# A change to a kernel

A Trainium2 kernel in raw Bass. Each change is traced through the code before it is run; then its result is given, and at the end why.

## The inputs

The reference program's inputs, by name, type and shape:

~~~text
L0_attn_x: float32 [1, 2048, 512]
L0_attn_w_qkv: float32 [512, 1536]
L0_attn_w_out: float32 [512, 512]
L0_attn_q_gain: float32 [16]
L0_ffn_gate_w: float32 [512, 8]
L0_ffn_w_gate: float32 [8, 512, 352]
L0_ffn_w_up: float32 [8, 512, 352]
L0_ffn_w_down: float32 [8, 352, 512]
L0_ffn_sw_gate: float32 [512, 704]
L0_ffn_sw_up: float32 [512, 704]
L0_ffn_sw_down: float32 [704, 512]
~~~

## The kernel

This version passes the check below. Parts that the changes do not touch are left out, as marked.

~~~python
from contextlib import ExitStack
import numpy as np
import concourse.bass as bass
import concourse.mybir as mybir
F32 = mybir.dt.float32
F32R = mybir.dt.float32r
BF16 = mybir.dt.bfloat16
I32 = mybir.dt.int32
U32 = mybir.dt.uint32
ALU = mybir.AluOpType
ACT = mybir.ActivationFunctionType
AX = mybir.AxisListType.X
P = 128
T, D = 2048, 512
NT, KC = T // P, D // P
HEADS, HD = 16, 32
HG = 4
NG = HEADS // HG
CH = 512
NC, TPC = T // CH, CH // P
E, TOPK, FH, FS = 8, 2, 352, 704
MAX_TILES = TOPK * T // P + E - 1
# ... lines 23 to 26 left out
STEP_AT = [0, 4, 12, 24, 40]
# ... lines 28 to 61 left out
def direct_of(g):
    return DIRECT_LAST if isinstance(g, int) and g == NG - 1 else DIRECT
# ... lines 64 to 66 left out
    at, at_first = table
# ... lines 68 to 88 left out
def build(nc, x, x_across, w_qkv, w_out, q_gain, gate_w, w_gate, w_up, w_down, sw_gate, sw_up, sw_down,
          rope_cos, rope_sin, numbers, out):
    with ExitStack() as ctx:
# ... lines 92 to 95 left out
        def at(name, offset, shape, dt):
            size = int(np.prod(shape[1:])) * (2 if dt == BF16 else 4)
            assert BASE + offset + size <= TOP, (name, offset, size)
            return nc.alloc_sbuf_tensor_at(name, shape, dt, offset=BASE + offset)
# ... lines 100 to 109 left out
        qk_even = at("qk_even", 176128, [P, 2, TPC, HG, HD], F32)
        qk_odd = at("qk_odd", 192512, [P, 2, TPC, HG, HD], F32)
        qk = [qk_even, qk_odd]
        squares = at("squares", 180224, [P, 2, TPC, HG, HD], F32)
        squares_third = at("squares_third", 69632, [P, 2, TPC, HG, HD], F32)
        squares_second = at("squares_second", 196608, [P, 2, TPC, HG, HD], F32)
        rope_prod = at("rope_prod", 207360, [P, 2, 2, TPC, HG // 2, HD // 2], F32)
        wqkv_raw = at("wqkv_raw", 129024, [P, KC, 3 * P], F32)
        turned_h = at("turned_h", 184320, [P, 2, CH], F32R)
        turned_l = at("turned_l", 188416, [P, 2, CH], F32R)
        y_norm = at("y_norm", 196608, [P, 2, CH], F32)
        inv_sum = at("inv_sum", 200704, [P, CH], F32)
        cos = at("cos", 202752, [P, NC, TPC, HD // 2], F32)
        sin = at("sin", 204800, [P, NC, TPC, HD // 2], F32)
        ident = at("ident", 209408, [P, P], F32)
        ident_b = at("ident_b", 206848, [P, P], BF16)
        mask_b = at("mask_b", 207104, [P, P], BF16)
        ones = at("ones", 209920, [P, HD], F32)
        gain = at("gain", 210048, [P, HEADS], F32)
        gain_abs = at("gain_abs", 210112, [P, HEADS], F32)
        shift = at("shift", 210176, [P, HEADS // 2], F32)
        sq_sum = at("sq_sum", 210208, [P, 2, TPC, HG], F32)
        inv_norm = at("inv_norm", 210464, [P, 2, TPC, HG], F32)
        newton = at("newton", 210592, [P, 2, TPC, HG], F32)
        shift_now = at("shift_now", 212128, [P, 2], F32)
        inv_col = at("inv_col", 210720, [P, CH // 32], F32)
        scores = ctx.enter_context(nc.psum_tensor("scores", [P, 2, 2, CH], F32))
        bank = [ctx.enter_context(nc.psum_tensor(f"bank{n}", [P, CH], F32)) for n in range(4)]
        y_ps, sums_ps, qkv_ps, turn_ps = bank
        y_dram = nc.dram_tensor("y_scratch", [NG, P, T], F32, kind="Internal").ap()
        turn_dram = nc.dram_tensor("turn_scratch", [NC, 2, 2, P, CH], F32, kind="Internal").ap()
        consts_ready, mask_filled = sem("consts_ready"), sem("mask_filled")
        tables_loaded = sem("tables_loaded")
        shift_steps, shift_copied = sem("shift_steps"), sem("shift_copied")
        x_loaded = [sem(f"x_loaded{n}") for n in range(len(X_UNITS))]
        xT_high, xT_low = sem("xT_high"), sem("xT_low")
        w_loaded, w_high, w_low = sem("w_loaded"), sem("w_high"), sem("w_low")
        qkv_done, qkv_copied = sem("qkv_done"), sem("qkv_copied")
        norm_steps, inv_normed, sums_inverted = sem("norm_steps"), sem("inv_normed"), sem("sums_inverted")
        normed = sem("normed")
        q_products, k_products, q_roped, k_roped = sem("q_products"), sem("k_products"), sem("q_roped"), sem("k_roped")
        turned, turn_high, turn_low = sem("turned"), sem("turn_high"), sem("turn_low")
        turn_stored = [sem(f"turn_stored{n}") for n in range(2)]
        q_stacked, k_stacked = sem("q_stacked"), sem("k_stacked")
        scores_ready, exp_done, pv_done = sem("scores_ready"), sem("exp_done"), sem("pv_done")
        masked, triangle_made = sem("masked"), sem("triangle_made")
        sum_dve, sum_pool = sem("sum_dve"), sem("sum_pool")
        sums_done, sums_read = sem("sums_done"), sem("sums_read")
        y_copied, y_ready = sem("y_copied"), sem("y_ready")
        y_stored = [sem(f"y_stored{n}") for n in range(2)]
        x1T_h = at("x1T_h", 0, [P, KC, T], F32R)
        x1T_l = at("x1T_l", 32768, [P, KC, T], F32R)
        x1 = at("x1", 65536, [P, NT, D], F32)
        x_res = at("x_res", 193536, [P, 4, D], F32)
        rows = at("rows", 106496, [P, 4, D], F32)
        y_raw = at("y_raw", 114688, [P, 4, NG, P], F32)
        wo_l = at("wo_l", 122880, [P, NG, D], F32R)
        gw_raw = at("gw_raw", 131072, [P, KC, E], F32)
        gw_split = at("gw_split", 131200, [P, KC, 2 * E], F32R)
        part = at("part", 201728, [2 * E, 2, CH], F32)
        wo_raw = at("wo_raw", 176128, [P, NG, D], F32)
        wo_h = at("wo_h", 185344, [P, NG, D], F32R)
        y_h = at("y_h", 98304, [P, 2, NG, P], F32R)
        y_l = at("y_l", 102400, [P, 2, NG, P], F32R)
        y_first = [at(f"y_first{n}", 8192 * (n // 2) + 4096 + 2048 * (n % 2), [P, NG, P], F32) for n in range(TPC)]
        x_first = [at(f"x_first{n}", 16384 + 8192 * (n // 2) + 4096 + 2048 * (n % 2), [P, D], F32) for n in range(TPC)]
        GATE, UP, DOWN = 0, 2 * KC * FH, 4 * KC * FH
        SLOT = 4 * KC * FH + 6 * D
        FIRST_H, SECOND_H = 2 * P + P // 2, 3 * P
        MIXED = P // 2
        GATE_0, UP_0, MIX_0, DOWN_0 = 0, 4 * KC * P, 8 * KC * P, 10 * KC * P
        GATE_1, UP_1, DOWN_1 = 0, 2 * KC * SECOND_H, 4 * KC * SECOND_H
        ffn_w = at("ffn_w", 98304, [P, 2, SLOT], F32R)
        spill = at("spill", 203776, [P, D], F32R)
        raw = at("raw", 167936, [P, SLOT // 2], F32)
        silu = at("silu", 185344, [P, 2, CH], F32)
        hid_h = at("hid_h", 189440, [P, 3, CH], F32R)
        hid_l = at("hid_l", 195584, [P, 3, CH], F32R)
        stage = at("stage", 201728, [P, 2, D], F32)
        R0 = 179200
        logits = at("logits", R0, [P, NT, E], F32)
        shares = at("shares", R0 + 512, [P, NT, E], F32)
        top_values = at("top_values", R0 + 1024, [P, NT, E], F32)
        top_index = at("top_index", R0 + 1536, [P, NT, E], U32)
        ended = at("ended", R0, [P, MAX_TILES, E - 1], F32)
        chosen = at("chosen", R0 + 2048, [P, TOPK, NT, E], F32)
        place = at("place", R0 + 3072, [P, NT, E], F32)
        earlier_b = at("earlier_b", R0 + 3584, [P, NT + 1, E], BF16)
        same_b = at("same_b", R0 + 3872, [P, E], BF16)
        scan = at("scan", R0 + 3904, [P, 4, E + 4], F32)
        placed = at("placed", R0 + 4096, [P, TOPK, NT, E], F32)
        totals_b = at("totals_b", R0 + 5888, [P, P], BF16)
        product = at("product", R0 + 5120, [P, NT, E], F32)
        chosen_b = at("chosen_b", R0 + 5632, [P, NT, E], BF16)
        row_max = at("row_max", 205824, [P, NT], F32)
        row_sum = at("row_sum", 205888, [P, NT], F32)
        top_float = at("top_float", 205952, [P, NT, TOPK], F32)
        place_float = at("place_float", 206080, [P, TOPK, NT], F32)
        tiles_int = at("tiles_int", 206208, [P, E], I32)
        tiles_of = at("tiles_of", 206240, [P, E], F32)
        tile_start = at("tile_start", 206336, [P, E], F32)
        tile_expert = at("tile_expert", 206368, [P, MAX_TILES], F32)
        weight = at("weight", 206528, [P, TOPK, NT], F32)
        x_tile = [at("x_tile0", 201728, [P, D], F32), at("x_tile1", 199424, [P, D], F32)]
        x_second = at("x_second", 203776, [P, D], F32)
        xt_h = at("xt_h", 185344, [P, KC, P], F32R)
        xt_l = at("xt_l", 187392, [P, KC, P], F32R)
        xt_second_h = at("xt_second_h", 189440, [P, KC, P], F32R)
        xt_second_l = at("xt_second_l", 191488, [P, KC, P], F32R)
        silu_t = at("silu_t", 193536, [P, FH], F32)
        hidden = at("hidden", 194944, [P, FH], F32)
        ht_h = at("ht_h", 196352, [P, 3, P], F32R)
        ht_l = at("ht_l", 197888, [P, 3, P], F32R)
        y_tile = at("y_tile", 189440, [P, 2, D], F32)
        extra = at("extra", 133120, [P, 4, TOPK, D], F32)
        stats = at("stats", 207360, [P, TPC, 6], F32)
        moments = at("moments", 207456, [P, TPC, 2], F32)
        var_eps = at("var_eps", 207488, [P, TPC], F32)
        rstd = at("rstd", 207616, [P, 2, TPC], F32)
        mean_over = at("mean_over", 207648, [P, 2, TPC], F32)
        ln_work = at("ln_work", 207552, [P, TPC], F32)
        minus_half = at("minus_half", 207680, [P, 1], F32)
        last_var = at("last_var", 207712, [P, TPC], F32)
        last_rstd = at("last_rstd", 207744, [P, TPC], F32)
        last_over = at("last_over", 207776, [P, TPC], F32)
        place_int = at("place_int", 210784, [P, TOPK, NT], I32)
        tile_slot = at("tile_slot", 210912, [P, MAX_TILES], I32)
        tile_needs = at("tile_needs", 211072, [P, MAX_TILES], I32)
        tile_numbers = at("tile_numbers", 211392, [P, MAX_TILES], F32)
        tri_b = at("tri_b", 211584, [P, P], BF16)
        ones_b = at("ones_b", 211840, [P, P], BF16)
        start_int = at("start_int", 212096, [P, E], I32)
        zeros = at("zeros", 212160, [P, P], F32)
        HC = [(0, P), (P, P), (2 * P, FH - 2 * P)]
        xs_dram = nc.dram_tensor("x_sorted", [MAX_TILES * P, D], F32, kind="Internal").ap()
        ys_dram = nc.dram_tensor("y_sorted", [MAX_TILES * P, D], F32, kind="Internal").ap()
        half_dram = nc.dram_tensor("first_half", [T, D], F32, kind="Internal").ap()
        lot0_high, lot0_low, ln_ready = sem("lot0_high"), sem("lot0_low"), sem("ln_ready")
        wo_loaded, wo_high, wo_low = sem("wo_loaded"), sem("wo_high"), sem("wo_low")
        y_loaded = [sem(f"y_loaded{n}") for n in range(4)]
        x_row_loaded = [sem(f"x_row_loaded{n}") for n in range(8)]
        y_high, y_low = sem("y_high"), sem("y_low")
        projected, res_added, ln_steps, x1_ready = sem("projected"), sem("res_added"), sem("ln_steps"), sem("x1_ready")
        x1_turned, x1T_high, x1T_low = sem("x1_turned"), sem("x1T_high"), sem("x1T_low")
        part_done, part_copied = sem("part_done"), sem("part_copied")
        logits_done, router_steps, router_exp, tables_made = sem("logits_done"), sem("router_steps"), sem("router_exp"), sem("tables_made")
        earlier_made, totalled, counted = sem("earlier_made"), sem("totalled"), sem("counted")
        ffn_loaded = [sem(f"ffn_loaded{n}") for n in range(3)]
        ffn_high, ffn_low = sem("ffn_high"), sem("ffn_low")
# ... lines 259 to 266 left out
        xs_turned, xt_high, xt_low = sem("xs_turned"), sem("xt_high"), sem("xt_low")
        tile_gated, tile_upped, tile_silu, tile_hidden = sem("tile_gated"), sem("tile_upped"), sem("tile_silu"), sem("tile_hidden")
# ... lines 269 to 288 left out
        gate_tile, up_tile, xt_ps, ht_ps, out_tile = scores[:, 0, 0], scores[:, 0, 1], scores[:, 1, 0], scores[:, 1, 1], bank[0]
        LOTS = E + 2
        PIECES = 3
        RAW_AT = [0, KC * FH, 2 * KC * FH]
        def slot_of(lot):
            return (lot + 1) % 2
        def weights_of(lot):
            if 0 < lot < LOTS - 1:
# ... lines 297 to 299 left out
        def raw_at(lot, piece):
            return (0, SECOND_H * KC, RAW_AT[2])[piece] if lot == LOTS - 1 else RAW_AT[piece]
        def areas_of(lot, piece):
            slot, start = slot_of(lot), raw_at(lot, piece)
            if lot == 0 and piece < 2:
                rows_ = raw[:, start:start + KC * FIRST_H].rearrange("p (k n) -> p k n", k=KC)
                full = [ffn_w[:, slot, f:f + 2 * KC * P].rearrange("p (k n) -> p k n", k=KC)
                        for f in ((GATE_0, UP_0)[piece] + low * 2 * KC * P for low in range(2))]
                mixed = [ffn_w[:, slot, f:f + KC * P].rearrange("p (k n) -> p k n", k=KC)[:, :, MIXED * piece:MIXED * (piece + 1)]
                         for f in (MIX_0 + low * KC * P for low in range(2))]
                return [(rows_[:, :, 0:2 * P], full), (rows_[:, :, 2 * P:FIRST_H], mixed)]
            if lot == 0:
                return [(raw[p0:p1, start + a:start + b], [ffn_w[p0:p1, slot, DOWN_0 + low * 3 * D + a:DOWN_0 + low * 3 * D + b] for low in range(2)])
                        for p0, p1, a, b in ((0, P, 0, 2 * D), (MIXED, P, 2 * D, 3 * D))]
            if lot == LOTS - 1 and piece < 2:
                n, first = KC * SECOND_H, (GATE_1, UP_1)[piece]
                return [(raw[:, start:start + n], [ffn_w[:, slot, first + low * n:first + (low + 1) * n] for low in range(2)])]
            if lot == LOTS - 1:
                return [(raw[:, start:start + 2 * D], [ffn_w[:, slot, DOWN_1 + low * 3 * D:DOWN_1 + low * 3 * D + 2 * D] for low in range(2)]),
                        (raw[:, start + 2 * D:start + 3 * D], [ffn_w[:, slot, DOWN_1 + 2 * D:DOWN_1 + 3 * D], spill[:]])]
            first = (GATE, UP, DOWN)[piece]
            n = KC * FH if piece < 2 else 3 * D
            r, full = FH - 2 * P, 2 * D
# ... lines 323 to 326 left out
            return [(raw[0:p, start + a:start + b],
                     [ffn_w[0:p, slot, first + low * n + a:first + low * n + b] for low in range(2)]) for p, a, b in cuts]
        def shared_chunks(half):
            return [(0, P), (0, P), (MIXED, P)] if half == 0 else [(0, P)] * 3
        def stationary(half, slot, which, low, k, hc):
            if half == 0 and hc == 2:
                first = MIX_0 + (low * KC + k) * P
            elif half == 0:
                first = (GATE_0, UP_0)[which] + (low * KC + k) * 2 * P + hc * P
            else:
                first = (GATE_1, UP_1)[which] + (low * KC + k) * SECOND_H + hc * P
            return ffn_w[:, slot, first:first + P]
        def shared_down(half, slot, low, hc):
            p0, p1 = shared_chunks(half)[hc]
            if half == 1 and (low, hc) == (1, 2):
                return spill[:]
            first = (DOWN_0, DOWN_1)[half] + (low * 3 + hc) * D
            return ffn_w[p0:p1, slot, first:first + D]
# ... lines 345 to 348 left out
        def load_piece(sp, lot, piece):
            if lot == 1:
                sp.wait_ge(lot0_low, piece + 1)
            if 1 < lot < LOTS - 1:
                sp.wait_ge(ffn_low, PIECES * (lot - 2) + piece + 1)
            if lot == LOTS - 1:
                sp.wait_ge(ffn_low, PIECES * (lot - 2) + (2, 3, 5)[piece])
# ... lines 356 to 359 left out
            else:
                sp.dma_start(to[:, 0:2 * D].rearrange("p (k n) -> p k n", k=2), src[0:2 * P].rearrange("(k p) n -> p k n", p=P)).then_inc(ffn_loaded[piece], 16)
                p0 = MIXED if lot == 0 else 0
                sp.dma_start(to[p0:p0 + src.shape[0] - 2 * P, 2 * D:3 * D], src[2 * P:]).then_inc(ffn_loaded[piece], 16)
        def tail_sync(sp):
            for n in range(2):
                sp.wait_ge(y_stored[n], 16 * NC * NG // 2)
            sp.wait_ge(y_ready, NC * NG)
            for t in range(TPC, 2 * TPC):
                load_x_row(sp, t)
            for t in range(2 * TPC, NT):
                if t >= TPC + 8:
                    sp.wait_ge(x1_ready, t - 7)
                load_x_row(sp, t)
                if t == 2 * TPC:
                    sp.wait_ge(sums_done, len(ADDING) * NG)
                    sp.wait_ge(wo_low, NG + 1)
                    for piece in range(PIECES):
                        load_piece(sp, 0, piece)
                sp.wait_ge(y_low, t - 3)
                sp.wait_ge(y_high, t - 3)
                load_y(sp, t)
            for piece in range(2):
                load_piece(sp, 1, piece)
            def store_half(t):
                sp.wait_ge(down_read, t + 1)
                sp.dma_start(half_dram[t * P:(t + 1) * P, :], stage[:, t % 2]).then_inc(half_stored[t % 2], 16)
            for t in range(TPC):
                store_half(t)
            for t in range(TPC, 2 * TPC):
                store_half(t)
            sp.wait_ge(router_steps, R_STEPS)
            load_piece(sp, 1, 2)
            wait_scattered(sp, SCATTER_ORDER[-1])
            for piece in range(PIECES):
                load_piece(sp, 2, piece)
            for n in range(2):
                sp.wait_ge(half_stored[n], 16 * STASHED // 2)
            sp.wait_ge(xs_first_loaded[1], 16 * KC)
            for c in range(STASHED // TPC):
                wait_scattered(sp, c)
                for t in range(TPC * c, TPC * (c + 1)):
                    sp.dma_start(x1[:, t], half_dram[t * P:(t + 1) * P, :]).then_inc(half_loaded, 16)
            for lot in range(3, LOTS):
                for piece in range(PIECES):
                    load_piece(sp, lot, piece)
            for t in list(range(NT - TPC)) + [NT - 2, NT - TPC, NT - 1]:
                if t <= NT - TPC:
                    sp.wait_ge(out_ready, t + 1)
                else:
                    sp.wait_ge(last_ready, t + 3 - NT)
                sp.dma_start(out_rows[t * P:(t + 1) * P, :], x1[:, t]).then_inc(out_stored, 16)
            sp.wait_ge(out_stored, 16 * NT)
        def tail_tensor(pe):
            pe.wait_ge(wo_high, NG + 1)
            pe.wait_ge(wo_low, NG + 1)
            for t in range(NT):
                pe.wait_ge(y_high, t + 1)
                pe.wait_ge(y_low, t + 1)
                if t >= 4:
                    pe.wait_ge(res_added, t - 3)
                for m, (ys, ws) in enumerate(((y_h, wo_h), (y_l, wo_h), (y_h, wo_l))):
                    for g in range(NG):
                        mm = nc.tensor.matmul(z_ps[t % 4], ys[:, t % 2, g, :], ws[:, g, :],
                                              start=(m == 0 and g == 0), stop=(m == 2 and g == NG - 1))
                mm.then_inc(projected, 1)
                if t >= TURN_LAG:
                    pe_turn_x1(pe, t - TURN_LAG)
                if t in PARTS_AT:
                    pe_parts(pe, PARTS_AT.index(t))
                if t - 1 in PARTS_AT:
                    pe_logits(pe, PARTS_AT.index(t - 1))
            for s in range(NT - TURN_LAG, NT - TPC):
                pe_turn_x1(pe, s)
# ... lines 434 to 440 stand in the diff
                step(engine, j, (j + 1) // 2, j % 2)
            pairs = (MAX_TILES - 7) // 2
            with engine.Fori(0, pairs) as pair:
                for odd in range(2):
                    step(engine, 2 * pair + (3 + odd), pair + 2, 1 - odd)
            for j in range(3 + 2 * pairs, MAX_TILES + 1):
                step(engine, j, (j + 1) // 2, j % 2)
        def is_tile(j):
            return not isinstance(j, int) or j < MAX_TILES
        def has_last(j):
# ... lines 451 to 499 stand in the diff
            return (xt_second_h, xt_second_l) if isinstance(i, int) and i == 1 else (xt_h, xt_l)
        def tile_product(to, slot, first, j):
            high, low_part = xt_of(j)
            for m, (xs, low) in enumerate(((high, 0), (low_part, 0), (high, 1))):
                for k in range(KC):
                    mm = nc.tensor.matmul(to[:, 0:FH], xs[:, k, :], moving(slot, first + (low * KC + k) * FH, FH),
                                          start=(m == 0 and k == 0), stop=(m == 2 and k == KC - 1))
            return mm
        def pe_turn_x1(pe, s):
            pe.wait_ge(x1_ready, s + 1)
            if s >= 2:
                pe.wait_ge(x1T_low, s - 1)
            for k in range(KC):
                mm = nc.tensor.transpose(x1T_ps[s % 2][:, k * P:(k + 1) * P], x1[:, s, k * P:(k + 1) * P], ident[:])
            mm.then_inc(x1_turned, 1)
        def pe_parts(pe, c):
            pe.wait_ge(x1T_high, TPC * (c + 1))
            pe.wait_ge(x1T_low, TPC * (c + 1))
            if c:
                pe.wait_ge(part_copied, c)
            for m, xs in enumerate((x1T_h, x1T_l)):
                for k in range(KC):
                    mm = nc.tensor.matmul(part_ps[0:2 * E, :], gw_split[:, k, :], xs[:, k, c * CH:(c + 1) * CH],
                                          start=(m == 0 and k == 0), stop=(m == 1 and k == KC - 1))
            mm.then_inc(part_done, 1)
        def pe_logits(pe, c):
            pe.wait_ge(part_copied, c + 1)
            for tt in range(TPC):
                t = TPC * c + tt
                mm = nc.tensor.transpose(logits_ps[:, 2 * E * t:2 * E * (t + 1)], part[:, c % 2, tt * P:(tt + 1) * P], ident[0:2 * E, 0:2 * E])
            mm.then_inc(logits_done, 1)
        def act_copy_parts(act, c):
            act.wait_ge(part_done, c + 1)
            if c >= 2:
# ... lines 534 to 540 stand in the diff
            if half == 0:
                pe.wait_ge(lot0_low, PIECES)
            for c in range(NC + 1):
                for hc, (p0, p1) in enumerate(shared_chunks(half)):
                    b = half * NC + c
                    if c < NC:
                        n = b * 3 + hc
                        if n >= 2:
                            pe.wait_ge(product_done, n - 1)
                        for which in range(1 if p0 else 2):
                            if half == 1 and c == 0 and hc == 0:
                                pe.wait_ge(ffn_low, PIECES * (lot - 1) + which + 1)
                            for m, (xs, low) in enumerate(((x1T_h, 0), (x1T_l, 0), (x1T_h, 1))):
                                for k in range(KC):
                                    mm = nc.tensor.matmul(scores[:, which, n % 2, :], stationary(half, slot, which, low, k, hc),
                                                          xs[:, k, c * CH:(c + 1) * CH],
                                                          start=(m == 0 and k == 0), stop=(m == 2 and k == KC - 1))
                            mm.then_inc(gated, 2 if p0 else 1)
                            if half == 0 and n == 2 and which == 0:
                                pe_parts(pe, 3)
                            if half == 1 and c == 0 and hc == 0 and which == 0:
                                pe_tile_down(pe, MAX_TILES)
                        if half == 0 and n == 0:
                            pe_parts(pe, 2)
                        if half == 0 and n < 2:
                            for s in range(NT - TPC + 2 * n, NT - TPC + 2 * n + 2):
                                pe_turn_x1(pe, s)
                        if half == 0 and 1 <= n < 3:
                            pe_logits(pe, n + 1)
                    if half == 1 and hc == 0 and c == 1:
                        pe.wait_ge(tile_copied, MAX_TILES)
                        pe.wait_ge(ffn_low, PIECES * lot)
                    if hc == 0 and 0 < c < NC:
                        for tt in range(TPC):
                            pe_shared_down(pe, half, slot, c - 1, tt, range(3))
                            if half == 0 and NC * (c - 1) + tt == TOTALS_AFTER:
                                pe_totals(pe)
                            if half == 0 and NC * (c - 1) + tt == COUNT_AFTER:
                                pe_count(pe)
                    if hc == 0 and c == NC:
                        for tt in range(2):
                            pe_shared_down(pe, half, slot, c - 1, tt, range(2))
                        for tt in range(2):
                            pe_shared_down(pe, half, slot, c - 1, tt, range(2, 3))
                        for tt in range(2, TPC):
                            pe_shared_down(pe, half, slot, c - 1, tt, range(3))
        def pe_shared_down(pe, half, slot, c, tt, parts):
            b = half * NC + c
            n = NC * b + tt
            if parts[0] == 0 and n >= 2:
                pe.wait_ge(down_read, n - 1)
            pe.wait_ge(hid_high, 3 * b + parts[-1] + 1)
            pe.wait_ge(hid_low, 3 * b + parts[-1] + 1)
            for k in parts:
                k0, k1 = shared_chunks(half)[k]
                for m, (hs, low) in enumerate(((hid_h, 0), (hid_l, 0), (hid_h, 1))):
                    mm = nc.tensor.matmul(bank[n % 2][:], hs[k0:k1, k, tt * P:(tt + 1) * P], shared_down(half, slot, low, k),
                                          start=(m == 0 and k == 0), stop=(m == 2 and k == 2))
            if parts[-1] == 2:
                mm.then_inc(down_done, 1)
        def pe_totals(pe):
            pe.wait_ge(router_steps, CHOSEN_STEPS)
            pe.wait_ge(tables_made, 1)
            nc.tensor.matmul(counts_ps[:, TOTALS:TOTALS + P], chosen_b[:].rearrange("p t e -> p (t e)"), ones_b[:],
                             start=True, stop=True).then_inc(totalled, 1)
        def pe_count(pe):
            pe.wait_ge(router_steps, TOTAL_STEPS)
            pe.wait_ge(earlier_made, 1)
            nc.tensor.matmul(counts_ps[:, 0:(NT + 1) * E], totals_b[:], earlier_b[:].rearrange("p t e -> p (t e)"), start=True, stop=False)
            nc.tensor.matmul(counts_ps[:, 0:NT * E], tri_b[:], chosen_b[:].rearrange("p t e -> p (t e)"), start=False, stop=True).then_inc(counted, 1)
# ... lines 611 to 617 left out
        def tail_scalar(act):
            for t in range(NT + 2):
# ... lines 620 to 624 left out
                if t in LOT0_HIGH_AT:
# ... lines 626 to 629 left out
                    for src, (high, low) in areas_of(0, piece):
# ... lines 631 to 638 left out
            each_tile(act, act_tile)
# ... lines 640 to 646 left out
        def load_x_tile(engine, to, first_row, landed):
            for q in range(KC):
                engine.dma_start(to[HD * q:HD * (q + 1)].rearrange("b (r n) -> b r n", r=KC),
                                 xs_dram[bass.ds(first_row, P), P * q:P * (q + 1)].rearrange("(r b) n -> b r n", b=HD)).then_inc(landed, 16)
        def act_split_x(act, i, odd):
            act.wait_ge(xs_turned, i + 1)
            if not isinstance(i, int) or i > 1:
                act.wait_ge(tile_upped, i)
            elif i:
# ... lines 656 to 658 left out
            nc.scalar.copy(by_token(xt_of(i)[0][:]), by_block(xt_ps)).then_inc(xt_high, 1)
            if not isinstance(i, int) or i + 2 < MAX_TILES:
                load_x_tile(act, x_tile[odd], (i + 2) * P, xs_loaded[odd])
        def act_tile(act, j, half, odd):
            if is_tile(j):
                act.wait_ge(tile_gated, j + 1)
                if has_last(j):
                    act.wait_ge(tile_hidden, j)
                nc.scalar.activation(silu_t[:], gate_tile[:, 0:FH], ACT.Silu).then_inc(tile_silu, 1)
            if has_last(j):
                act.wait_ge(hid_turned, j)
                if not isinstance(j, int) or j > 1:
                    act.wait_ge(tile_done, j)
                nc.scalar.copy(ht_h[:, 0:2], ht_ps[:, 0:2 * P].rearrange("p (k n) -> p k n", k=2))
                nc.scalar.copy(ht_h[0:FH - 2 * P, 2], ht_ps[0:FH - 2 * P, 2 * P:3 * P]).then_inc(ht_high, 1)
            if has_next(j):
                act_split_x(act, j + 1, 1 - odd)
            if has_last(j):
                act.wait_ge(tile_done, j + 1)
                if not isinstance(j, int) or j > 2:
                    act.wait_ge(ys_stored[1 - odd], 16 * half - 16)
                nc.scalar.copy(y_tile[:, 1 - odd], out_tile[:]).then_inc(tile_copied, 1)
                act.wait_ge(tile_copied, j)
                act.dma_start(ys_dram[bass.ds((j - 1) * P, P), :], y_tile[:, 1 - odd]).then_inc(ys_stored[1 - odd], 16)
# ... lines 683 to 690 left out
        def act_shared(act, half):
            for c in range(NC):
                b = half * NC + c
                for hc, (p0, p1) in enumerate(shared_chunks(half)):
# ... lines 695 to 698 left out
                    if half == 1 and n == 3 * NC:
                        act.wait_ge(ht_low, MAX_TILES)
                        for i in range(2):
                            act.wait_ge(ys_stored[i], 16 * ((MAX_TILES + 1 - i) // 2))
# ... lines 703 to 719 left out
                    if half == 0 and n == ROUTER_AT[0]:
                        act.wait_ge(router_steps, 6)
# ... lines 722 to 756 left out
        def tail_vector(dve):
            for t in range(NT + 2):
# ... lines 759 to 772 left out
                if t in LOT0_LOW_AT:
                    piece = LOT0_LOW_AT.index(t)
                    dve.wait_ge(lot0_high, piece + 1)
                    for src, (high, low) in areas_of(0, piece):
                        last = nc.vector.tensor_tensor(low, src, high.bitcast(F32), ALU.subtract)
                    last.then_inc(lot0_low, 1)
            dve_shared(dve, 0)
            each_tile(dve, dve_tile)
            dve_shared(dve, 1)
            first = slice(0, TPC - 1)
            dve.wait_ge(last_powered, 1)
            nc.vector.scalar_tensor_tensor(last_over[:, first], moments[:, first, 0], -1.0, last_rstd[:, first], ALU.mult, ALU.mult).then_inc(last_steps, 1)
# ... lines 785 to 820 left out
        def dve_turn_x(dve, i, half, odd):
            second = isinstance(i, int) and i == 1
            if isinstance(i, int) and i < 2:
                dve.wait_ge(xs_first_loaded[i], 16 * KC)
            else:
                dve.wait_ge(xs_loaded[odd], 16 * KC * half)
            if not isinstance(i, int) or i:
                dve.wait_ge(xt_low, i)
            else:
                dve.wait_ge(product_done, 3 * NC)
            nc.vector.transpose(xt_ps, (x_second if second else x_tile[odd])[:]).then_inc(xs_turned, 1)
        def dve_split_x(dve, i):
            dve.wait_ge(xt_high, i + 1)
            high, low = xt_of(i)
            nc.vector.tensor_tensor(by_token(low[:]), by_block(xt_ps), by_token(high[:].bitcast(F32)),
                                    ALU.subtract).then_inc(xt_low, 1)
        def dve_tile(dve, j, half, odd):
            if has_last(j):
# ... lines 839 to 841 left out
                nc.vector.tensor_tensor(ht_l[0:FH - 2 * P, 2], ht_ps[0:FH - 2 * P, 2 * P:3 * P],
                                        ht_h[0:FH - 2 * P, 2].bitcast(F32), ALU.subtract).then_inc(ht_low, 1)
            first = isinstance(j, int) and j == 0
            if has_next(j):
                dve_turn_x(dve, j + 1, half, 1 - odd)
            if first:
                dve_split_x(dve, 1)
            if is_tile(j):
                dve.wait_ge(tile_silu, j + 1)
                dve.wait_ge(tile_upped, j + 1)
                if has_last(j):
                    dve.wait_ge(hid_turned, j)
                nc.vector.tensor_tensor(hidden[:], silu_t[:], up_tile[:, 0:FH], ALU.mult).then_inc(tile_hidden, 1)
            if has_next(j) and not first:
# ... lines 856 to 952 left out
        R_STEPS = 40
        step = [0]
        def done(inst):
            inst.then_inc(router_steps, 1)
            step[0] += 1
            nc.vector.wait_ge(router_steps, step[0])
        def router(dve, part):
# ... lines 960 to 973 left out
            elif part == 1:
# ... lines 975 to 984 left out
            elif part == 2:
# ... lines 986 to 999 left out
            elif part == 3:
# ... lines 1001 to 1005 left out
            elif part == 4:
# ... lines 1007 to 1010 left out
            elif part == 5:
                done(ve.tensor_scalar(tile_start[:], scan[:, 3, 3:E + 3], 1.0, None, ALU.add))
                done(ve.tensor_copy(start_int[:], tile_start[:]))
                shape = [P, MAX_TILES, E - 1]
# ... lines 1015 to 1017 left out
            else:
                done(ve.tensor_copy(tile_slot[:], tile_expert[:]))
                done(ve.tensor_scalar(tile_slot[:], tile_slot[:], 1, None, ALU.bitwise_and))
                done(ve.tensor_scalar(tile_expert[:], tile_expert[:], 1.0, float(PIECES), ALU.add, ALU.mult))
                done(ve.tensor_copy(tile_needs[:], tile_expert[:]))
                assert step[0] == R_STEPS, step[0]
        def split_piece(pool, lot, piece):
            m = PIECES * (lot - 1) + piece
            pool.wait_ge(ffn_loaded[piece], (16 if piece < 2 else 32) * (lot + 1))
            if lot == LOTS - 1 and piece == 2:
                pool.wait_ge(half_stored[1], 16 * STASHED // 2)
            areas = areas_of(lot, piece)
            for src, (high, low) in areas:
# ... lines 1031 to 1034 left out
            for src, (high, low) in areas:
                last = nc.gpsimd.tensor_tensor(low, src, high.bitcast(F32), ALU.subtract)
            last.then_inc(ffn_low, 1)
        def pool_split_wo(pool, piece):
# ... lines 1039 to 1042 left out
            if piece < NG:
                raw_part, high, low = wo_raw[:, piece], wo_h[:, piece], wo_l[:, piece]
                one = ones[:, 0:1].broadcast_to([P, D])
            else:
                raw_part, high, low = gw_raw[:], gw_split[:, :, 0:E], gw_split[:, :, E:2 * E]
# ... lines 1048 to 1050 left out
            nc.gpsimd.tensor_tensor(low, raw_part, high.bitcast(F32), ALU.subtract).then_inc(wo_low, 1)
        def tail_gpsimd(pool):
# ... lines 1053 to 1059 left out
            pool.wait_ge(router_steps, 4)
            nc.gpsimd.affine_select(out=earlier_b[:], in_=same_b[:].unsqueeze(1).broadcast_to([P, NT + 1, E]), compare_op=ALU.is_gt, fill=0.0,
                                    base=0, pattern=[[E, NT + 1], [0, E]], channel_multiplier=-1).then_inc(earlier_made, 1)
            pool.wait_ge(router_steps, CHOSEN_STEPS)
            for piece in range(2):
                split_piece(pool, 1, piece)
            pool.wait_ge(router_steps, PLACE_STEPS)
            pool.wait_ge(zero_filled, 16 * MAX_TILES)
            sent = 0
            for c in SCATTER_ORDER:
                for t in range(TPC * c, TPC * (c + 1)):
                    for k in range(TOPK):
# ... lines 1072 to 1074 left out
                        nc.gpsimd.indirect_dma_start(out=xs_dram, out_offset=bass.IndirectOffsetOnAxis(ap=place_int[:, k, t:t + 1], axis=0),
# ... lines 1076 to 1083 left out
            pool.wait_ge(router_steps, R_STEPS)
            pool.wait_ge(down_done, NT)
            for lot in range(2, LOTS):
                if lot >= 3:
                    pool.wait_ge(tile_done, pool.value_load(start_int[0:1, lot - 2:lot - 1], min_val=1, max_val=MAX_TILES + 1))
                for piece in range(PIECES):
                    split_piece(pool, lot, piece)
            pool.wait_ge(tile_done, MAX_TILES + 1)
            for i in range(2):
                pool.wait_ge(ys_stored[i], 16 * ((MAX_TILES + 1 - i) // 2))
            for t in range(NT):
# ... lines 1095 to 1099 left out
                for k in range(TOPK):
                    nc.gpsimd.indirect_dma_start(out=extra[:, t % 4, k], out_offset=None, in_=ys_dram,
                                                 in_offset=bass.IndirectOffsetOnAxis(ap=place_int[:, k, t:t + 1], axis=0)).then_inc(gathered[t % 4], 16)
# ... lines 1103 to 1107 left out
        def later(g):
            return not isinstance(g, int) or g > 0
        def sums_before(g, i):
            return len(ADDING) * g + ADDING.index(i)
        def has_following(g):
            return not isinstance(g, int) or g + 1 < NG
# ... lines 1114 to 1130 left out
        def _(sp):
# ... lines 1132 to 1140 left out
            sp.dma_start(tile_numbers[:], numbers.rearrange("(a h) -> a h", a=1).broadcast_to([P, MAX_TILES])).then_inc(numbers_loaded, 16)
            def fill_zeros(part):
# ... lines 1143 to 1145 left out
                sp.dma_start(rows.rearrange("r d -> (r d)").rearrange("(p m n) -> p m n", p=P, n=P),
                             zeros[:].unsqueeze(1).broadcast_to([P, D // P, P])).then_inc(zero_filled, 16)
# ... lines 1148 to 1212 left out
        def pe_project(g, c, tt):
# ... lines 1214 to 1218 left out
            elif n >= 3:
# ... lines 1220 to 1224 left out
            for m, (xs, ws) in enumerate(((xT_h, wqkv_h), (xT_l, wqkv_h), (xT_h, wqkv_l))):
                if tt == 0 and c == 0 and m == 2:
                    nc.tensor.wait_ge(w_low, g + 1)
                for k in range(KC):
                    mm = nc.tensor.matmul(qkv_bank(n)[:, 0:3 * P], xs[:, k, tok], ws[:, k, :],
                                          start=(m == 0 and k == 0), stop=(m == 2 and k == KC - 1))
            mm.then_inc(qkv_done, 1)
        def pe_turn(g, c, which):
# ... lines 1233 to 1239 left out
            for tt in range(TPC):
                mm = nc.tensor.transpose(turn_ps[:, tt * P:(tt + 1) * P],
                                         qk[c % 2][:, which, tt].rearrange("p h d -> p (h d)"), ident[:])
            mm.then_inc(turned, 1)
        def pe_scores(g, slot):
# ... lines 1245 to 1251 left out
            for p in range(2):
                if later(g) or slot:
                    nc.tensor.wait_ge(exp_done, 2 * n + p - 1)
                elif p == 0:
# ... lines 1256 to 1258 left out
                for hh in range(2):
                    h = 2 * p + hh
                    by_product = slot in MASK_BY_PRODUCT
                    mm = nc.tensor.matmul(scores[:, p, hh, lo:CH], k_stack[0:3 * HD, h, j * P:(j + 1) * P],
                                          q_stack[0:3 * HD, i % 2, h, lo:CH], start=True, stop=not by_product)
                    if by_product:
                        mm = nc.tensor.matmul(scores[:, p, hh, lo:lo + P], ident_b[:], mask_b[:],
                                              start=False, stop=True)
                mm.then_inc(scores_ready, 1)
# ... lines 1268 to 1284 left out
        def pe_values(g, slot):
# ... lines 1286 to 1294 left out
            if slot in direct_of(g):
                first = min(direct_of(g) & set(range(STEP_AT[i], STEP_AT[i + 1]))) == slot
                if first and (later(g) or i):
                    nc.tensor.wait_ge(sums_read, step)
                for h in range(HG):
                    nc.tensor.matmul(sums_ps[HD * h:HD * (h + 1), lo:CH], ones[:], exponents(g, slot)[:, h, lo:CH],
                                     start=first, stop=(slot == last))
            for h in range(HG):
                mm = nc.tensor.matmul(y_ps[HD * h:HD * (h + 1), lo:CH],
                                      v_sb[:, j, HD * h:HD * (h + 1)], exponents(g, slot)[:, h, lo:CH],
                                      start=(slot == STEP_AT[i]), stop=(slot == last))
            mm.then_inc(pv_done, 1)
        def pe_sums(g, i):
            nc.tensor.wait_ge(sum_dve, added(g, STEP_AT[i + 1] - 1))
            for h in range(HG):
                mm = nc.tensor.matmul(sums_ps[HD * h:HD * (h + 1), :], ones[:], key_sum[:, h, :],
                                      start=False, stop=(STEP_AT[i + 1] - 1 not in direct_of(g)))
            mm.then_inc(sums_done, 1)
# ... lines 1313 to 1360 left out
        def act_copy_y(g, i):
# ... lines 1362 to 1365 left out
            elif i == 0:
# ... lines 1367 to 1385 left out
        def _(act):
            for kind, n in OPENING_HIGH:
                if kind == "x":
                    act_x_high(n)
                elif kind == "p":
# ... lines 1391 to 1393 left out
            def group(g):
# ... lines 1395 to 1398 left out
                nc.scalar.copy(shift_now[:], shift[:, bass.ds(2 * g, 2)]).then_inc(shift_copied, 1)
# ... lines 1400 to 1445 left out
        def dve_norms(g, c, inside=None):
# ... lines 1447 to 1455 left out
            nc.vector.tensor_tensor(inv_norm[:, 0], inv_norm[:, 0],
                                    gain[:, bass.ds(HG * g, HG)].unsqueeze(1).broadcast_to([P, TPC, HG]),
# ... lines 1458 to 1465 left out
        def rotate(engine, which, C, c, products, done):
            half, shape = HD // 2, [P, TPC, HG // 2, HD // 2]
            even, prod = qk[c % 2][:, which, :, 0::2, :], rope_prod[:, which]
            first, second = even[:, :, :, 0:half], even[:, :, :, half:HD]
# ... lines 1470 to 1472 left out
            engine.tensor_tensor(prod[:, 1], first, sn, ALU.mult)
            engine.tensor_tensor(first, first, cs, ALU.mult)
            engine.tensor_tensor(second, second, cs, ALU.mult).then_inc(products, 1)
            engine.wait_ge(products, C + 1)
            engine.tensor_tensor(first, first, prod[:, 0], ALU.subtract).then_inc(done, 1)
# ... lines 1478 to 1523 left out
        def _(dve):
            for kind, n in OPENING_LOW:
                if kind == "x":
                    dve_x_low(n)
                elif kind == "w":
                    dve_split_w(0)
                    dve_first_w_low()
                elif kind == "shift":
                    dve_shift(dve)
                elif kind == "norm":
                    dve_norms(0, n)
                elif kind == "rotate":
# ... lines 1536 to 1596 left out
def kernel(L0_attn_x, L0_attn_w_qkv, L0_attn_w_out, L0_attn_q_gain, L0_ffn_gate_w, L0_ffn_w_gate, L0_ffn_w_up,
# ... lines 1598 to 1600 left out
    half = HD // 2
# ... lines 1602 to 1605 left out
    def by_quarter(w):
        return w.reshape(E, KC, KC, HD, FH).transpose(0, 2, 1, 3, 4).reshape(E, D, FH)
    def by_row(table):
        return table.reshape(NT, P, half).transpose(1, 0, 2).reshape(P, NT * half)
    arrays = dict(x=L0_attn_x, x_across=x_across, w_qkv=w_grouped, w_out=L0_attn_w_out, q_gain=L0_attn_q_gain,
                  gate_w=L0_ffn_gate_w, w_gate=by_quarter(L0_ffn_w_gate), w_up=by_quarter(L0_ffn_w_up), w_down=L0_ffn_w_down,
                  sw_gate=L0_ffn_sw_gate, sw_up=L0_ffn_sw_up, sw_down=L0_ffn_sw_down,
                  rope_cos=by_row(np.cos(theta)), rope_sin=by_row(np.sin(theta)), numbers=np.arange(MAX_TILES, dtype=np.float32))
# ... lines 1614 to 1621 left out
~~~

## The check

Each version is built for the chip and then run in the instruction-level simulator with its race detector on. The run must end, and the outputs must be finite and agree with the reference within bounds. A version can fail by a data race, a semaphore race, a deadlock, NaN or inf, wrong values, a read of memory that it has not written, or a refusal by the build. The simulator fills memory that was never written with NaN and refuses most reads of bytes that still belong to an earlier tile. The race detector takes semaphore waits and drains, with what follows from them, as order. Queue order serves between TensorE's matmuls and transposes, except in the row-tile case below; on another engine it does not order a compute instruction's write after an earlier compute instruction's read, whatever the distance. It also counts as data races, when nothing orders them, two engines on one PSUM bank and 32-partition quadrant, reads included; two matmuls from different row tiles of one tiling mode into one bank and quadrant; and two Pool instructions in which different Q7 cores both read or both write the same 16 partitions, the cores being counted from each operand's start partition. A wait on an engine's compute instruction covers its earlier compute instructions. Most reads of SBUF or PSUM bytes last written under another tensor's name are refused, padding included.

## Change 1, to the kernel above

~~~diff
--- before.py
+++ after.py
@@ -434,7 +434,8 @@
             pe_shared(pe, 0)
             pe.wait_ge(product_done, 3 * NC)
             pe.sem_inc(tile_done, 1)
-            each_tile(pe, pe_tile)
+            for j in range(MAX_TILES + 1):
+                pe_tile(pe, j)
             pe_shared(pe, 1)
         def each_tile(engine, step):
             for j in range(3):
@@ -451,49 +452,43 @@
             return not isinstance(j, int) or j > 0
         def has_next(j):
             return not isinstance(j, int) or j + 1 < MAX_TILES
-        def pe_tile(pe, j, half, odd):
-            if isinstance(j, int) and j == 0:
-                slot = slot_of(1)
+        slots = [slot_of(1)]
+        def pe_tile(pe, j):
+            if 0 < j < MAX_TILES:
+                if j == 1:
+                    pe.wait_ge(router_steps, R_STEPS)
+                needs = pe.value_load(tile_needs[0:1, j:j + 1], min_val=1, max_val=PIECES * LOTS)
+                slots.append(pe.value_load(tile_slot[0:1, j:j + 1], min_val=0, max_val=1))
+                pe.wait_ge(ffn_low, needs)
+                pe.wait_ge(tile_hidden, j)
+            elif j == 0:
                 pe.wait_ge(ffn_low, PIECES)
-                pe.wait_ge(xt_high, 1)
-                pe.wait_ge(xt_low, 1)
-                tile_product(gate_tile, slot, GATE, j).then_inc(tile_gated, 1)
-            elif is_tile(j):
-                if isinstance(j, int) and j == 1:
-                    pe.wait_ge(router_steps, R_STEPS)
-                needs = pe.value_load(tile_needs[0:1, bass.ds(j, 1)], min_val=1, max_val=PIECES * LOTS)
-                slot = pe.value_load(tile_slot[0:1, bass.ds(j, 1)], min_val=0, max_val=1)
-                pe.wait_ge(ffn_low, needs)
+            if j < MAX_TILES:
                 pe.wait_ge(xt_high, j + 1)
                 pe.wait_ge(xt_low, j + 1)
-                if has_last(j):
-                    pe.wait_ge(tile_silu, j)
+                tile_product(gate_tile, slots[j], GATE, j).then_inc(tile_gated, 1)
+            if j > 0:
+                if j == MAX_TILES:
                     pe.wait_ge(tile_hidden, j)
-                tile_product(gate_tile, slot, GATE, j).then_inc(tile_gated, 1)
-            if has_last(j):
-                pe.wait_ge(tile_hidden, j)
-                if not isinstance(j, int) or j > 1:
+                if j > 1:
                     pe.wait_ge(ht_low, j - 1)
                 for k, (k0, kn) in enumerate(HC):
                     mm = nc.tensor.transpose(ht_ps[0:kn, k * P:(k + 1) * P], hidden[:, k0:k0 + kn], ident[:])
                 mm.then_inc(hid_turned, 1)
-            if is_tile(j):
-                tile_product(up_tile, slot, UP, j).then_inc(tile_upped, 1)
-            if has_last(j) and is_tile(j):
-                pe_tile_down(pe, j)
+            if j < MAX_TILES:
+                tile_product(up_tile, slots[j], UP, j).then_inc(tile_upped, 1)
+                if j > 0:
+                    pe_tile_down(pe, j)
         def pe_tile_down(pe, j):
-            if isinstance(j, int) and j == 1:
-                slot_before = slot_of(1)
+            if j == 1:
                 pe.wait_ge(down_read, NT)
-            else:
-                slot_before = pe.value_load(tile_slot[0:1, bass.ds(j - 1, 1)], min_val=0, max_val=1)
             pe.wait_ge(ht_high, j)
             pe.wait_ge(ht_low, j)
-            if not isinstance(j, int) or j > 1:
+            if j > 1:
                 pe.wait_ge(tile_copied, j - 1)
             for m, (hs, low) in enumerate(((ht_h, 0), (ht_l, 0), (ht_h, 1))):
                 for k, (k0, kn) in enumerate(HC):
-                    mm = nc.tensor.matmul(out_tile[:], hs[0:kn, k, :], moving(slot_before, DOWN + (low * 3 + k) * D, D, kn),
+                    mm = nc.tensor.matmul(out_tile[:], hs[0:kn, k, :], moving(slots[j - 1], DOWN + (low * 3 + k) * D, D, kn),
                                           start=(m == 0 and k == 0), stop=(m == 2 and k == 2))
             mm.then_inc(tile_done, 1)
         def xt_of(i):
@@ -534,7 +529,8 @@
                 act.wait_ge(logits_done, c - 1)
             nc.scalar.copy(part[:, c % 2], part_ps[0:2 * E, :]).then_inc(part_copied, 1)
         def moving(slot, first, n, rows_=P):
-            return ffn_w[0:rows_, bass.ds(slot, 1), first:first + n].rearrange("p a n -> p (a n)")
+            as_bytes = ffn_w[0:rows_].bitcast(mybir.dt.uint8).rearrange("p a n -> p (a n)")
+            return as_bytes[:, bass.ds(slot * (4 * SLOT) + 4 * first, 4 * n)].bitcast(F32R)
         def pe_shared(pe, half):
             lot = half * (LOTS - 1)
             slot = slot_of(lot)
~~~

### Trace

1. The diff, hunk by hunk.
- Hunk 1: `each_tile(pe, pe_tile)` becomes a Python loop over j = 0..MAX_TILES. TensorE loses its `Fori`; ScalarE and VectorE keep theirs.
- Hunk 2, `pe_tile`: a list `slots` holds the loaded `tile_slot` values. The wait `tile_silu >= j` and one of two `tile_hidden >= j` waits go.
- Hunk 2, `pe_tile_down`: the second `value_load` of `tile_slot[j-1]` is replaced by `slots[j - 1]`.
- Hunk 3: `moving` views `ffn_w` as uint8, slices by a byte offset, and casts back to F32R. It feeds the matmuls into `gate_tile`, `up_tile` and `out_tile`.

2. Constants. MAX_TILES = 2·2048/128 + 8 − 1 = 39. SLOT = 4·4·352 + 6·512 = 8704 elements, 34816 bytes. A row of `ffn_w` is 69632 bytes. GATE = 0, UP = 2816, DOWN = 5632. `slot_of(1)` = 0.

3. Does the unrolled loop cover the same trips? The old `each_tile` ran j = 0..2, then pairs = 16 trips of two (j = 3..34), then j = 35..39. The new loop runs j = 0..39. Gate and up run for j = 0..38, so `tile_gated` and `tile_upped` end at 39. Transposes run for j = 1..39, so `hid_turned` ends at 39. `pe_tile_down` runs for j = 1..38 in the loop and for 39 in `pe_shared`. With the `sem_inc`, `tile_done` ends at 40, which meets `pool.wait_ge(tile_done, MAX_TILES + 1)`.

4. The waits, trip by trip.
- j = 0: `ffn_low >= 3`, `xt_high >= 1`, `xt_low >= 1`, gate with slot 0, then up. No transpose.
- j = 1: `router_steps >= 40`, two loads, `ffn_low >= needs`, `tile_hidden >= 1`, `xt_high`/`xt_low >= 2`, gate, transposes, up, down with `down_read >= 16`.
- j = 20: `tile_hidden >= 20`, `xt >= 21`, gate, `ht_low >= 19`, transposes, up, down after `ht_high`/`ht_low >= 20` and `tile_copied >= 19`.
- j = 39: `tile_hidden >= 39`, `ht_low >= 38`, transposes only.

The `tile_hidden` wait now stands before the `xt` waits. All three precede the same matmul, so the set of conditions is unchanged and no new cycle forms.

5. Is the removed `tile_silu >= j` still covered? It kept gate matmul j from overwriting `gate_tile` while ScalarE's `activation(silu_t[:], gate_tile[:, 0:FH], ACT.Silu)` of tile j−1 was reading it. In `dve_tile` for tile j−1, `dve.wait_ge(tile_silu, j + 1)` reads as `tile_silu >= j`. It comes before the multiply that brings `tile_hidden` to j. So `pe.wait_ge(tile_hidden, j)` implies it through two semaphore waits.

6. Is the removed second `tile_hidden` wait needed? The transposes read `hidden`, and the up matmul overwrites `up_tile`, which that multiply read. For 0 < j < 39 the wait at the head of the trip precedes both on TensorE's stream. For j = 39 the line `if j == MAX_TILES: pe.wait_ge(tile_hidden, j)` supplies it.

7. Does `slots` index correctly? It starts as [0], and trips 1..38 each append one entry, so `slots[j]` belongs to tile j. Down for j = 1 takes `slots[0]` = 0, as `slot_before = slot_of(1)` did. Down for j = 39 takes `slots[38]`, which exists because `pe_shared(pe, 1)` is traced after the loop. `tile_slot` is last written inside the router's 40 steps, and every load follows `router_steps >= 40`. The kept value equals what the reload returned.

8. The address arithmetic of `moving`. The old element offset was slot·8704 + first, count n. The new byte offset is slot·34816 + 4·first, count 4n bytes, which is n elements after the cast.
- Gate, slot 0, low 0, k 0: bytes 0..1408.
- Up, slot 1, low 1, k 3: first = 2816 + 7·352 = 5280, bytes 55936..57344.
- Down, slot 1, low 1, k 2: first = 5632 + 5·512 = 8192, bytes 34816 + 32768 = 67584..69632, ending exactly at the row's end.

All offsets are multiples of 4. The shape is [rows_, n] of F32R, the partition range stays `0:rows_`, and the tensor is still `ffn_w`, written by GpSimd's `split_piece`. The Trainium skill ("SBUF — State Buffer") takes partitions from dim 0 alone, and the merged `(a n)` stays inside one row. The bytes read are the same as before.

9. Does the new view disturb the ordering against the weight writer? The matmuls of tile j read slot `slots[j]` while GpSimd may fill the other slot. The executed range stays in one slot by step 8. `pool.wait_ge(tile_done, start_int[lot - 2])` holds back the overwrite, and `tile_done` counts as before. Reads follow `ffn_low >= needs`, and down of tile j−1 follows the earlier trip's wait.

10. Register use. Inside the old `Fori`, 32 tiles shared one traced body of two tiles. Now TensorE has 38·2 = 76 `value_load`s in a straight line. Each trip also has 24 + 9 matmuls with a register-held address, of which 8 + 8 + 6 = 22 are distinct offsets. Is every loaded value live to the end? `needs` is last used at `wait_ge(ffn_low, needs)`. `slots[j]` is last used in down of trip j+1. By use, at most three loaded values are live at once. The Python list, however, holds all 38 slot values until the build ends, and the offsets are new expressions on them. If registers are released by last use, the demand is small. If they are released only when the value object goes, 38 are held. The Trainium skill does not say how many registers a sequencer has. The lines that create `nc` and compile it are left out, so this cannot be settled from the printed code.

11. The cast of a dynamically sliced uint8 view to F32R needs an offset divisible by 4. The expression slot·34816 + 4·first is divisible for both slot values. The Trainium skill ("SBUF — State Buffer") says a register-held start address is not checked for alignment by the back end, and these addresses are aligned anyway. For `slots[0]` the offset is a plain integer.

12. Weighing. Counts, waits and addresses close in steps 3 to 9, so no race, deadlock or wrong value follows from the printed lines. The riskiest new access is the gate matmul's write to `gate_tile` without `tile_silu`, closed by `pe.wait_ge(tile_hidden, j)` together with `dve.wait_ge(tile_silu, j + 1)`. What remains possible is a refusal at build, over registers for the 76 unrolled loads or over the dynamic cast; neither is shown by the code. The forecast is a pass, with a build refusal as a close second.

Verdict before the run: it passes the check (chance of passing: 54 in 100).

### Result

The version passed the check.

## Why change 1 passed

A near version read memory that it had not written, or went out of bounds:

~~~text
RuntimeError: Attempt to read data for sbuf tensor weights_from0_107 (id: 64) accessed memory that's potentially conflicting with
  - ffn_w_106 (line 99, 
~~~

From that version to this one:

~~~diff
--- before.py
+++ after.py
@@ -181,6 +181,4 @@
         GATE_1, UP_1, DOWN_1 = 0, 2 * KC * SECOND_H, 4 * KC * SECOND_H
         ffn_w = at("ffn_w", 98304, [P, 2, SLOT], F32R)
-        weights_from = {first: at(f"weights_from{first}", 98304 + 4 * first, [P, 2, SLOT], F32R)
-                        for first in [GATE + n * FH for n in range(4 * KC)] + [DOWN + n * D for n in range(6)]}
         spill = at("spill", 203776, [P, D], F32R)
         raw = at("raw", 167936, [P, SLOT // 2], F32)
@@ -532,5 +530,6 @@
             nc.scalar.copy(part[:, c % 2], part_ps[0:2 * E, :]).then_inc(part_copied, 1)
         def moving(slot, first, n, rows_=P):
-            return weights_from[first][0:rows_, bass.ds(slot, 1), 0:n].rearrange("p a n -> p (a n)")
+            as_bytes = ffn_w[0:rows_].bitcast(mybir.dt.uint8).rearrange("p a n -> p (a n)")
+            return as_bytes[:, bass.ds(slot * (4 * SLOT) + 4 * first, 4 * n)].bitcast(F32R)
         def pe_shared(pe, half):
             lot = half * (LOTS - 1)
~~~

The unrolled loop drops waits, and each one stays covered. `tile_silu >= j` follows from `pe.wait_ge(tile_hidden, j)`, because `dve_tile` runs `dve.wait_ge(tile_silu, j + 1)` before the multiply that increments `tile_hidden`.

The other exposed place is `moving`, and the near version broke there. It read the weights through `weights_from[first]`, tensors allocated over the bytes of `ffn_w` under names of their own. For `first` = GATE = 0, `weights_from0` starts at 98304, exactly on `ffn_w`. The expert weights are written there only as `ffn_w`, through `areas_of` in `split_piece`; nothing writes under the name `weights_from0`. The message names that pair: a read of `weights_from0_107` conflicting with `ffn_w_106`. The reader is likely the gate matmul of tile 0, the first use of `moving`.

The rule is the check's: most reads of bytes last written under another tensor's name are refused. The message shows it applied.

The passing line `as_bytes = ffn_w[0:rows_].bitcast(mybir.dt.uint8)...` keeps the tensor `ffn_w` and changes only the view. The slice that starts at `slot * (4 * SLOT) + 4 * first` ends at most at 34816 + 32768 + 2048 = 69632, the row's end. The version was not run on the chip, and the simulator's pass settles nothing there.

The trace in hindsight. No step that carries the verdict is found false; step 10's "24 + 9" register-held matmuls in each trip is too many for trip 1, whose down reads `slots[0]`, a plain integer. Step 8 decided it: "the tensor is still `ffn_w`, written by GpSimd's `split_piece`" is the point on which the near version failed, and its byte ranges recount correctly. Steps 5 and 6 closed the removed waits. Step 12 named the `gate_tile` write as the riskiest access; the near version's run shows the name under which `moving` reads was the live risk.

Step 10 rested on left-out lines and could not settle register use for the 76 `value_load`s. Step 11 checked only the alignment of the cast of a dynamically sliced uint8 view, and step 12 left open whether the build accepts it. The result settles both for this build: it was accepted, and the run ended within bounds.

To carry over. When a change rewrites how a matmul operand is addressed in SBUF, check that the new view still derives from the tensor the writer used, since this check refuses most reads of bytes last written under another tensor's name. Then recount the byte range at the last slot and the largest offset.
